# Expert weight staging reworked: w12 loads moved to the sync queue, high-part copies split per matrix, and the w2 low parts shared between two engines

A Trainium2 kernel in raw Bass, reviewed for correctness before it was run.

## The reference

~~~python
import numpy as np
import jax
import jax.numpy as jnp
def _softmax(x, axis=-1):
    return jax.nn.softmax(x, axis=axis)
def _gelu(x):
    return jax.nn.gelu(x, approximate=True)
def _silu(x):
    return jax.nn.silu(x)
def _sigmoid(x):
    return jax.nn.sigmoid(x)
def _layernorm(x, axis=-1, eps=1e-05):
    m = jnp.mean(x, axis=axis, keepdims=True)
    v = jnp.var(x, axis=axis, keepdims=True)
    return (x - m) / jnp.sqrt(v + eps)
def _scatter_add(tgt, idx, src, axis=0):
    return tgt.at[idx].add(src)
def _segment_sum(src, seg, n):
    return jax.ops.segment_sum(src, seg, n)
kernel_name = 'mk_macaron_d1_jaxref_r4_c3013c'
def setup_inputs(seed: int=0):
    np.random.seed(seed)
    _w = jnp.asarray
    def _L0_attn_setup():
        import jax, jax.numpy as jnp
        import numpy as np
        B, L, D, N, K = (4, 1024, 256, 64, 3)
        EPS = 1e-06
        def _ssm(x, win, wout, logA, Bp, Cp, logdt):
            dt = jnp.exp(logdt)
            A = -jnp.exp(logA)
            Abar = jnp.exp(A * dt)
            denom = jnp.where(jnp.abs(A) < EPS, jnp.ones_like(A), A)
            frac = jnp.where(jnp.abs(A) < EPS, dt, (Abar - 1.0) / denom)
            Bbar = frac * Bp
            u = jnp.einsum('bld,nd->bln', x, win)
            h0 = jnp.zeros((x.shape[0], win.shape[0]), x.dtype)
            def step(h, ut):
                h = h * Abar + ut * Bbar
                return (h, h * Cp)
            _, ys = jax.lax.scan(step, h0, jnp.swapaxes(u, 0, 1))
            y = jnp.swapaxes(ys, 0, 1)
            return jnp.einsum('bln,dn->bld', y, wout)
        key = jax.random.key(seed)
        ks = jax.random.split(key, 24)
        f32 = jnp.float32
        inp = {'T': jax.random.normal(ks[0], (B, L, D), f32), 'norm_scale': jnp.ones((D,), f32), 'in_w': jax.random.normal(ks[1], (2 * D, D), f32) * (1.0 / np.sqrt(D)), 'in_b': jnp.zeros((2 * D,), f32), 'dw_w': jax.random.normal(ks[2], (D, 1, K), f32) * (1.0 / np.sqrt(K)), 'dw_b': jnp.zeros((D,), f32), 'pw_w': jax.random.normal(ks[3], (D, D), f32) * (1.0 / np.sqrt(D)), 'pw_b': jnp.zeros((D,), f32), 'f_win': jax.random.normal(ks[4], (N, D), f32) * (1.0 / np.sqrt(D)), 'f_wout': jax.random.normal(ks[5], (D, N), f32) * (1.0 / np.sqrt(N)), 'f_logA': jax.random.normal(ks[6], (N,), f32) * 0.02, 'f_B': jax.random.normal(ks[7], (N,), f32) * 0.02, 'f_C': jax.random.normal(ks[8], (N,), f32) * 0.02, 'f_logdt': jnp.array(0.0, f32), 'b_win': jax.random.normal(ks[9], (N, D), f32) * (1.0 / np.sqrt(D)), 'b_wout': jax.random.normal(ks[10], (D, N), f32) * (1.0 / np.sqrt(N)), 'b_logA': jax.random.normal(ks[11], (N,), f32) * 0.02, 'b_B': jax.random.normal(ks[12], (N,), f32) * 0.02, 'b_C': jax.random.normal(ks[13], (N,), f32) * 0.02, 'b_logdt': jnp.array(0.0, f32), 'out_w': jax.random.normal(ks[14], (D, D), f32) * (1.0 / np.sqrt(D)), 'out_b': jnp.zeros((D,), f32)}
        return inp
    _L0_attn_in = _L0_attn_setup()
    def _L0_ffn_setup():
        import jax, jax.numpy as jnp
        import numpy as np
        B, S, H, I, E, K = (2, 512, 256, 512, 8, 2)
        key = jax.random.key(seed)
        k1, k2, k3, k4, k5 = jax.random.split(key, 5)
        scale_h = 1.0 / np.sqrt(H)
        scale_i = 1.0 / np.sqrt(I)
        return {'x': jax.random.normal(k1, (B, S, H), dtype=jnp.float32), 'Wg': jax.random.normal(k2, (H, E), dtype=jnp.float32) * scale_h, 'W11': jax.random.normal(k3, (E, H, I), dtype=jnp.float32) * scale_h, 'W12': jax.random.normal(k4, (E, H, I), dtype=jnp.float32) * scale_h, 'W2': jax.random.normal(k5, (E, I, H), dtype=jnp.float32) * scale_i}
    _L0_ffn_in = _L0_ffn_setup()
    _d = {'L0_attn_T': _L0_attn_in['T'], 'L0_attn_norm_scale': _L0_attn_in['norm_scale'], 'L0_attn_in_w': _L0_attn_in['in_w'], 'L0_attn_in_b': _L0_attn_in['in_b'], 'L0_attn_dw_w': _L0_attn_in['dw_w'], 'L0_attn_dw_b': _L0_attn_in['dw_b'], 'L0_attn_pw_w': _L0_attn_in['pw_w'], 'L0_attn_pw_b': _L0_attn_in['pw_b'], 'L0_attn_f_win': _L0_attn_in['f_win'], 'L0_attn_f_wout': _L0_attn_in['f_wout'], 'L0_attn_f_logA': _L0_attn_in['f_logA'], 'L0_attn_f_B': _L0_attn_in['f_B'], 'L0_attn_f_C': _L0_attn_in['f_C'], 'L0_attn_f_logdt': _L0_attn_in['f_logdt'], 'L0_attn_b_win': _L0_attn_in['b_win'], 'L0_attn_b_wout': _L0_attn_in['b_wout'], 'L0_attn_b_logA': _L0_attn_in['b_logA'], 'L0_attn_b_B': _L0_attn_in['b_B'], 'L0_attn_b_C': _L0_attn_in['b_C'], 'L0_attn_b_logdt': _L0_attn_in['b_logdt'], 'L0_attn_out_w': _L0_attn_in['out_w'], 'L0_attn_out_b': _L0_attn_in['out_b'], 'L0_ffn_Wg': _L0_ffn_in['Wg'], 'L0_ffn_W11': _L0_ffn_in['W11'], 'L0_ffn_W12': _L0_ffn_in['W12'], 'L0_ffn_W2': _L0_ffn_in['W2']}
    _x0 = _d['L0_attn_T']
    _d['L0_attn_T'] = jax.random.normal(jax.random.fold_in(jax.random.key(seed), 1), (1, 4096, 256), dtype=_x0.dtype)
    del _x0
    return _d
def reference(L0_attn_T, L0_attn_norm_scale, L0_attn_in_w, L0_attn_in_b, L0_attn_dw_w, L0_attn_dw_b, L0_attn_pw_w, L0_attn_pw_b, L0_attn_f_win, L0_attn_f_wout, L0_attn_f_logA, L0_attn_f_B, L0_attn_f_C, L0_attn_f_logdt, L0_attn_b_win, L0_attn_b_wout, L0_attn_b_logA, L0_attn_b_B, L0_attn_b_C, L0_attn_b_logdt, L0_attn_out_w, L0_attn_out_b, L0_ffn_Wg, L0_ffn_W11, L0_ffn_W12, L0_ffn_W2):
    def _L0_attn_ref(T, norm_scale, in_w, in_b, dw_w, dw_b, pw_w, pw_b, f_win, f_wout, f_logA, f_B, f_C, f_logdt, b_win, b_wout, b_logA, b_B, b_C, b_logdt, out_w, out_b):
        import jax, jax.numpy as jnp
        import numpy as np
        B, L, D, N, K = (4, 1024, 256, 64, 3)
        EPS = 1e-06
        def _ssm(x, win, wout, logA, Bp, Cp, logdt):
            dt = jnp.exp(logdt)
            A = -jnp.exp(logA)
            Abar = jnp.exp(A * dt)
            denom = jnp.where(jnp.abs(A) < EPS, jnp.ones_like(A), A)
            frac = jnp.where(jnp.abs(A) < EPS, dt, (Abar - 1.0) / denom)
            Bbar = frac * Bp
            u = jnp.einsum('bld,nd->bln', x, win)
            h0 = jnp.zeros((x.shape[0], win.shape[0]), x.dtype)
            def step(h, ut):
                h = h * Abar + ut * Bbar
                return (h, h * Cp)
            _, ys = jax.lax.scan(step, h0, jnp.swapaxes(u, 0, 1))
            y = jnp.swapaxes(ys, 0, 1)
            return jnp.einsum('bln,dn->bld', y, wout)
        rms = jnp.sqrt(jnp.mean(T * T, axis=-1, keepdims=True) + EPS)
        Tn = T / rms * norm_scale
        xz = Tn @ in_w.T + in_b
        x, z = jnp.split(xz, 2, axis=-1)
        gate = jax.nn.sigmoid(z)
        xc = jnp.swapaxes(x, 1, 2)
        xc = jax.lax.conv_general_dilated(xc, dw_w, window_strides=(1,), padding=[(K // 2, K // 2)], dimension_numbers=('NCH', 'OIH', 'NCH'), feature_group_count=D)
        xc = xc + dw_b[None, :, None]
        xc = jnp.einsum('bdl,ed->bel', xc, pw_w) + pw_b[None, :, None]
        x_conv = jnp.swapaxes(xc, 1, 2)
        y_f = _ssm(x_conv, f_win, f_wout, f_logA, f_B, f_C, f_logdt)
        y_b = _ssm(jnp.flip(x_conv, axis=1), b_win, b_wout, b_logA, b_B, b_C, b_logdt)
        y_b = jnp.flip(y_b, axis=1)
        y = (y_f + y_b) * gate
        y = y @ out_w.T + out_b
        return T + y
    def _L0_ffn_ref(x, Wg, W11, W12, W2):
        import jax, jax.numpy as jnp
        import numpy as np
        B, S, H, I, E, K = (2, 512, 256, 512, 8, 2)
        gate_scores = jax.nn.softmax(x @ Wg, axis=-1)
        topk_scores, topk_idx = jax.lax.top_k(gate_scores, K)
        topk_scores = topk_scores / (topk_scores.sum(-1, keepdims=True) + 1e-08)
        gate = jnp.einsum('bsh,ehi->bsei', x, W11)
        value = jnp.einsum('bsh,ehi->bsei', x, W12)
        fused = gate * jax.nn.sigmoid(gate) * value
        expert_out = jnp.einsum('bsei,eih->bseh', fused, W2)
        gathered = jnp.take_along_axis(expert_out, topk_idx[..., None], axis=2)
        out = jnp.sum(topk_scores[..., None] * gathered, axis=2)
        return out
    x = L0_attn_T
    x = x + 0.5 * _L0_ffn_ref(_layernorm(x, axis=-1), L0_ffn_Wg, L0_ffn_W11, L0_ffn_W12, L0_ffn_W2)
    x = x + _L0_attn_ref(_layernorm(x, axis=-1), L0_attn_norm_scale, L0_attn_in_w, L0_attn_in_b, L0_attn_dw_w, L0_attn_dw_b, L0_attn_pw_w, L0_attn_pw_b, L0_attn_f_win, L0_attn_f_wout, L0_attn_f_logA, L0_attn_f_B, L0_attn_f_C, L0_attn_f_logdt, L0_attn_b_win, L0_attn_b_wout, L0_attn_b_logA, L0_attn_b_B, L0_attn_b_C, L0_attn_b_logdt, L0_attn_out_w, L0_attn_out_b)
    x = x + 0.5 * _L0_ffn_ref(_layernorm(x, axis=-1), L0_ffn_Wg, L0_ffn_W11, L0_ffn_W12, L0_ffn_W2)
    return x
_drawn_inputs = setup_inputs
def setup_inputs(seed=0):
    import zlib
    import numpy as np
    out = dict(_drawn_inputs(seed))
    spreads = {'L0_attn_norm_scale': (1.0, 0.2),
     'L0_attn_in_b': (0.0, 0.1),
     'L0_attn_dw_b': (0.0, 0.1),
     'L0_attn_pw_b': (0.0, 0.1),
     'L0_attn_out_b': (0.0, 0.1)}
    factors = {}
    for name, (base, spread) in spreads.items():
        noise = np.random.default_rng([zlib.crc32(name.encode()), seed]).standard_normal(out[name].shape)
        drawn = base * np.exp(spread * noise) if base else spread * noise
        out[name] = jnp.asarray(drawn.astype(out[name].dtype))
    for name, factor in factors.items():
        out[name] = (out[name] * factor).astype(out[name].dtype)
    return out
~~~

## The kernel before

This version passed the check below.

Parts that the change does not touch are left out, as marked.

~~~python
from contextlib import ExitStack
import concourse.bass as bass
from concourse import mybir
F32 = mybir.dt.float32
F32R = mybir.dt.float32r
I32 = mybir.dt.int32
U32 = mybir.dt.uint32
ALU = mybir.AluOpType
ACT = mybir.ActivationFunctionType
AX = mybir.AxisListType
P = 128
L, D = 4096, 256
E, I, TOPK = 8, 512, 2
N = 64
DC, IC = D // P, I // P
NT = L // P
G = 4
CH = G * P
NCH = NT // G
ET = L * TOPK // P + E - 1
NQ = NT * TOPK
QB = 4
NQB = NQ // QB
ROWS = L + P
LN_EPS, RMS_EPS, SUM_EPS, A_EPS = 1e-5, 1e-6, 1e-8, 1e-6
C_NS, C_INB, C_DWW, C_DWB, C_PWB, C_LOGA, C_B, C_C, C_LOGDT = 0, 2, 6, 12, 14, 16, 17, 18, 19
NCOLS = 20
def build(nc, x, wg, w11, w12, w2, in_wt, pw, wint, woutt, out_wt, out_b, cols, out):
    ctx = ExitStack()
    with ctx:
        def sb(name, shape, dt=F32):
            return ctx.enter_context(nc.sbuf_tensor(name, shape, dt))
        def sem(name):
            return ctx.enter_context(nc.semaphore(name))
        xn_dram = nc.dram_tensor("xn_rows", [ROWS, D], F32, kind="Internal").ap()
        x1_dram = nc.dram_tensor("x1_rows", [ROWS, D], F32, kind="Internal").ap()
        w11_lo_dram = nc.dram_tensor("w11_lo_rows", [P, E * DC * I], F32, kind="Internal").ap()
        w12_lo_dram = nc.dram_tensor("w12_lo_rows", [P, E * DC * I], F32, kind="Internal").ap()
        w2_lo_dram = nc.dram_tensor("w2_lo_rows", [P, E * IC * D], F32, kind="Internal").ap()
        w11_hi = sb("w11_hi", [P, E * DC, I], F32R)
        w12_hi = sb("w12_hi", [P, E * DC, I], F32R)
        with nc.sbuf_tensor("x_all", [P, NT, D], F32) as x_all:
            pass
        w2_raw = x_all[:]
        w2_hi = sb("w2_hi", [P, E * IC, D], F32R)
        wg_sb = sb("wg_sb", [P, DC, E])
        inw_sb = sb("inw_sb", [P, DC, 2 * D])
# ... lines 48 to 61 left out
        ABAR, BBAR, UB, EXPA, DT, AA, ADT, DEN, RDEN, FRAC, ONE = range(11)
        with nc.sbuf_tensor("seq", [P, DC, L + 8], F32) as seq, nc.sbuf_tensor("gate", [P, DC, L], F32) as gate:
            pass
        w11_lo = sb("w11_lo", [P, E * DC * I + DC * 8], F32R)[:, 0:E * DC * I].rearrange("p (k i) -> p k i", i=I)
        w12_lo = sb("w12_lo", [P, E * DC, I], F32R)[:]
        w11_raw = seq[:].rearrange("p h l -> p (h l)")[:, 0:E * DC * I].rearrange("p (k i) -> p k i", i=I)
        w12_raw = gate[:].rearrange("p h l -> p (h l)").rearrange("p (k i) -> p k i", i=I)
        with nc.sbuf_tensor("states", [P, 2, CH], F32) as states:
            pass
        xt_hi = [sb(f"xt_hi{b}", [P, DC, P], F32R)[:] for b in range(2)]
        xt_lo = [sb(f"xt_lo{b}", [P, DC, P], F32R)[:] for b in range(2)]
        with nc.sbuf_tensor("work", [P, 7168], F32) as work:
# ... lines 74 to 111 left out
        R = [part(k * 256, NT * E) for k in range(10)]
# ... lines 113 to 124 left out
        zeros = states[:, 0, 0:D]
        w2_piece = [a[:, h, :] for a in (inw_sb, states) for h in range(2)]
        iota_i = sb("iota_i", [P, P], I32)
        bank = [ctx.enter_context(nc.psum_tensor(f"bank{k}", [P, 512], F32)) for k in range(8)]
        ps_t = bank[0:2]
        ps_p = bank[2:6]
        ps_l = bank[6]
        ps_u = bank[7]
        ps_x, ps_f = bank[0], bank[1]
        ps_g, ps_v = bank[2:4], bank[4:6]
        s_cols, s_setw, s_wg, s_attw = (sem(n) for n in ("s_cols", "s_setw", "s_wg", "s_attw"))
        s_w2 = [sem(f"s_w2_{b}") for b in range(4)]
        w2_hi_ready, w2_lo_ready, w2_lo_in = sem("w2_hi_ready"), sem("w2_lo_ready"), sem("w2_lo_in")
        w2_lo_out = [sem(f"w2_lo_out{b}") for b in range(4)]
        inw_ready = sem("inw_ready")
        pool_const, const_ready = sem("pool_const"), sem("const_ready")
        ssm_exp, ssm_step, ssm_ready, wct_done, wct_ready = (sem(n) for n in ("ssm_exp", "ssm_step", "ssm_ready", "wct_done", "wct_ready"))
        pads_out = sem("pads_out")
        w_raw = [sem(f"w_raw{b}") for b in range(2)]
        w_hi, lo11_ready, lo12_ready, lo_out, lo_in, xt_step = (sem(n) for n in ("w_hi", "lo11_ready", "lo12_ready", "lo_out", "lo_in", "xt_step"))
        x1_out = sem("x1_out")
        x_in = [sem(f"x_in{b}") for b in range(2)]
        x_out = [sem(f"x_out{b}") for b in range(2)]
        xn_out = [sem(f"xn_out{b}") for b in range(2)]
        ln_step, mv_ready, rstd_step, rstd_ready, norm_ready = (sem(n) for n in ("ln_step", "mv_ready", "rstd_step", "rstd_ready", "norm_ready"))
        tr_done, xnt_ready, logits_done, logits_copied = (sem(n) for n in ("tr_done", "xnt_ready", "logits_done", "logits_copied"))
        neg_mean, t_step = sem("neg_mean"), sem("t_step")
        kept, t_ready, res_step, res_ready = (sem(n) for n in ("kept", "t_ready", "res_step", "res_ready"))
        proj_done, xz_ready, states_in = sem("proj_done"), sem("xz_ready"), sem("states_in")
        conv_step, conv_ready, u_done, u_ready, fwd_done = (sem(n) for n in ("conv_step", "conv_ready", "u_done", "u_ready", "fwd_done"))
        bwd_done, y_done, yg_ready, o_done, x2_ready = (sem(n) for n in ("bwd_done", "y_done", "yg_ready", "o_done", "x2_ready"))
        route_step, route_exp, ranks_done, route_const, oh_ready, id_ready, score_ready, inv_used, inv_done, slots_ready = (
            sem(n) for n in ("route_step", "route_exp", "ranks_done", "route_const", "oh_ready", "id_ready", "score_ready", "inv_used", "inv_done", "slots_ready"))
        gather_idx, scatter_idx = sem("gather_idx"), sem("scatter_idx")
        xg_in = [sem(f"xg_in{p}") for p in range(2)]
        xg_tr, xt_ready, g_done, v_done, sg_ready, f_step, f_ready = (sem(n) for n in ("xg_tr", "xt_ready", "g_done", "v_done", "sg_ready", "f_step", "f_ready"))
        f_tr, ft_hi_ready, ft_ready, ye_done, ye_ready, added = (sem(n) for n in ("f_tr", "ft_hi_ready", "ft_ready", "ye_done", "ye_ready", "added"))
        block = ctx.enter_context(nc.Block())
        def rows(dram, c):
            return dram[bass.ds(c * CH, CH), :].rearrange("(j p) d -> p j d", p=P)
        RS = 40
        PAR = [(ET + 1) // 2, ET // 2]
        W2_PIECES = E * IC // 2
        @block.sync
        def _(sp):
            def load_x(c, b):
                sp.dma_start(x_all[:, bass.ds(c * G, G), :], rows(x, c)).then_inc(x_in[b], 16)
            for b in range(2):
                load_x(b, b)
            sp.dma_start(wg_sb[:], wg.rearrange("(c p) e -> p c e", p=P)).then_inc(s_wg, 16)
            with sp.Fori(0, NCH // 2 - 1) as j:
                for b in range(2):
                    sp.wait_ge(x_in[b], j * 16 + 16)
                    load_x(j * 2 + (b + 2), b)
            sp.dma_start(pw_sb, pw.rearrange("(c p) d -> p c d", p=P)).then_inc(s_setw, 16)
            sp.dma_start(wint_sb, wint.rearrange("(c p) n -> p c n", p=P)).then_inc(s_setw, 16)
            sp.dma_start(woutt_sb, woutt).then_inc(s_setw, 16)
            sp.wait_ge(const_ready, 1)
            for dram in (xn_dram, x1_dram, out):
                sp.dma_start(dram[L:ROWS, :], zeros).then_inc(pads_out, 16)
            for b in range(2):
                sp.wait_ge(xn_out[b], 16 * (NCH // 2))
            for b in range(4):
                sp.dma_start(w2_raw[:, b * NT // 4:(b + 1) * NT // 4, :], w2[b * E // 4:(b + 1) * E // 4].rearrange("e (c p) d -> p (e c) d", p=P)).then_inc(s_w2[b], 16)
            with sp.Fori(0, W2_PIECES // 4) as j:
                for b in range(4):
                    k = j * 4 + b
                    sp.wait_ge(w2_lo_ready, k + 1)
                    sp.dma_start(w2_lo_dram[:, bass.ds(k * 2 * D, 2 * D)], w2_piece[b]).then_inc(w2_lo_out[b], 16)
            sp.dma_start(x1_dram[0:L, :].rearrange("(p t) d -> p (t d)", p=P), x.rearrange("(p t) d -> p (t d)", p=P)).then_inc(x1_out, 16)
            for b in range(4):
                sp.wait_ge(w2_lo_out[b], 16 * (W2_PIECES // 4))
            sp.dma_start(inw_sb[:], in_wt.rearrange("(c p) n -> p c n", p=P)).then_inc(s_attw, 16)
            sp.dma_start(outw_sb[:], out_wt.rearrange("(c p) n -> p c n", p=P)).then_inc(s_attw, 16)
            sp.dma_start(outb_sb[:], out_b.to_broadcast([P, D])).then_inc(s_attw, 16)
            def load_w2_lo(r, e, b):
                n = e * 16 + E * 16 * r
                if not (isinstance(n, int) and n == 0):
                    sp.wait_ge(w2_lo_in, n)
                sp.dma_start(w2_lo[:, b * IC:(b + 1) * IC, :].bitcast(F32).rearrange("p c d -> p (c d)"),
                             w2_lo_dram[:, bass.ds(e * IC * D, IC * D)]).then_inc(w2_lo_in, 16)
            def first_w2_lo(r):
                sp.wait_ge(slots_ready, r + 1)
                for e in range(2):
                    load_w2_lo(r, e, e)
            def next_w2_lo(r):
                with sp.Fori(0, E // 2 - 1) as j:
                    for b in range(2):
                        used = sp.value_load(tile_ends[0:1, bass.ds(j * 2 + b, 1)], min_val=0, max_val=ET) + (r * ET + 1)
                        sp.wait_ge(ye_done, used)
                        load_w2_lo(r, j * 2 + (b + 2), b)
                sp.wait_ge(w2_lo_in, E * 16 * (r + 1))
            first_w2_lo(0)
            sp.wait_ge(lo11_ready, E)
            sp.wait_ge(lo12_ready, E)
            for e in range(E):
                for b, (lo, dram) in enumerate(((w11_lo, w11_lo_dram), (w12_lo, w12_lo_dram))):
                    sp.dma_start(dram[:, e * DC * I:(e + 1) * DC * I],
                                 lo[:, e * DC:(e + 1) * DC, :].bitcast(F32).rearrange("p k i -> p (k i)")).then_inc(lo_out, 16)
                    sp.wait_ge(lo_out, e * 32 + 16 * (b + 1))
            next_w2_lo(0)
            sp.wait_ge(added, 16 * ET)
            for b in range(2):
                sp.dma_start(xin[b], rows(x1_dram, b)).then_inc(x_in[b], 16)
            with sp.Fori(0, NCH // 2 - 1) as j:
                for b in range(2):
                    sp.wait_ge(norm_ready, j * 2 + (NCH + b + 1))
# ... lines 232 to 237 left out
            def store_x2(i, b, c, ahead):
# ... lines 239 to 243 left out
                sp.wait_ge(norm_ready, i + (2 * NCH + 1))
                sp.dma_start(rows(xn_dram, c), xn[b]).then_inc(xn_out[b], 16)
            with sp.Fori(0, NCH // 2 - 2) as j:
                for b in range(2):
                    store_x2(j * 2 + b, b, j * -2 + (NCH - 1 - b), j * -2 + (NCH - 4 - b))
# ... lines 249 to 251 left out
            for b in range(2):
                sp.wait_ge(xn_out[b], 16 * NCH)
                sp.wait_ge(x_out[b], 16 * (NCH // 2))
            sp.wait_ge(states_in, NCH)
            sp.dma_start(w11_lo.bitcast(F32).rearrange("p k i -> p (k i)"), w11_lo_dram).then_inc(lo_in, 16)
            sp.wait_ge(yg_ready, NCH)
            sp.dma_start(w12_lo.bitcast(F32).rearrange("p k i -> p (k i)"), w12_lo_dram).then_inc(lo_in, 16)
            first_w2_lo(1)
            next_w2_lo(1)
            sp.wait_ge(pads_out, 48)
            for b in range(2):
                sp.wait_ge(x_out[b], 16 * (NCH // 2))
                sp.wait_ge(xn_out[b], 16 * NCH)
            sp.wait_ge(added, 2 * 16 * ET)
        @block.gpsimd
        def _(pool):
# ... lines 268 to 287 left out
            nc.gpsimd.tensor_copy(tok_id[:].rearrange("p t k -> p (t k)"), iota_i[:, 0:NQ]).then_inc(const_ready, 1)
            def rsqrt_ln(k, b):
                pool.wait_ge(mv_ready, k + 1)
                nc.gpsimd.tensor_tensor(vars_[:, b, 0, :], mv[:, b, :, 1], ln_eps[:], ALU.add).then_inc(rstd_step, 1)
# ... lines 292 to 311 left out
            def route_consts(r):
                if r == 0:
                    pool.wait_ge(wct_ready, 1)
                else:
                    pool.wait_ge(o_done, NCH)
                nc.gpsimd.memset(before, 1.0)
# ... lines 318 to 322 left out
            def id_onehots(r):
                with pool.Fori(0, NQB // 4) as j:
                    for b in range(4):
                        s = j * 4 + b
# ... lines 327 to 329 left out
            def experts(r):
# ... lines 331 to 338 left out
                def scatter(t, p, first=False):
# ... lines 340 to 343 left out
                    nc.gpsimd.tensor_copy(idx_s[:], idx_i[:, bass.ds(t, 1)]).then_inc(scatter_idx, 1)
                    dst = x1_dram if r == 0 else out
                    pool.wait_ge(pads_out, 48)
                    pool.wait_ge(scatter_idx, done)
# ... lines 348 to 350 left out
                for b in range(2):
                    pool.wait_ge(xn_out[b], 16 * (NCH // 2) * (r + 1))
                pool.wait_ge(pads_out, 48)
                if r == 0:
                    pool.wait_ge(x1_out, 16)
                else:
                    for b in range(2):
                        pool.wait_ge(x_out[b], 16 * (NCH // 2))
                for t in range(2):
                    copy = nc.gpsimd.tensor_copy(idx_g[t][:], idx_i[:, t:t + 1])
                    if r == 0:
                        link(copy)
                    else:
                        copy.then_inc(gather_idx, 1)
                        pool.wait_ge(gather_idx, base - 1 + t)
                    nc.gpsimd.indirect_dma_start(xg[t], None, xn_dram, bass.IndirectOffsetOnAxis(ap=idx_g[t][:], axis=0)).then_inc(xg_in[t], 16)
                for t in range(2, 5):
                    gather(t, t % 2)
                scatter(0, 0, first=True)
                with pool.Fori(0, (ET - 5) // 2) as h:
                    for p in range(2):
                        gather(h * 2 + (5 + p), 1 - p)
                        scatter(h * 2 + (1 + p), 1 - p)
                for t in range(ET - 4, ET):
                    scatter(t, t % 2)
            def low_part(e):
                k = bass.ds(e * DC, DC)
                pool.wait_ge(w_hi, e + 1)
                nc.gpsimd.tensor_tensor(w12_lo[:, k, :], w12_raw[:, k, :], w12_hi[:, k, :].bitcast(F32), ALU.subtract).then_inc(lo12_ready, 1)
            for k in range(3):
                rsqrt_ln(k, k % 2)
            with pool.Fori(0, (NCH - 4) // 2) as j:
                for b in range(2):
                    rsqrt_ln(j * 2 + (b + 3), 1 - b)
                    low_part(j * 2 + b)
            rsqrt_ln(NCH - 1, 1)
            low_part(NCH - 4)
            route_consts(0)
            for e in range(NCH - 3, E):
                low_part(e)
            with pool.Fori(0, W2_PIECES // 4) as j:
                for b in range(4):
                    k = j * 4 + b
                    pool.wait_ge(w2_hi_ready, k + 1)
                    nc.gpsimd.tensor_tensor(w2_piece[b], w2_piece[b], w2_hi[:, bass.ds(k * 2, 2), :].bitcast(F32).rearrange("p c d -> p (c d)"),
                                            ALU.subtract).then_inc(w2_lo_ready, 1)
            id_onehots(0)
            experts(0)
            with pool.Fori(0, NCH // 2) as j:
                for b in range(2):
                    rsqrt_rms(j * 2 + b, b)
            pool.wait_ge(s_attw, 48)
            for b in range(2):
                residual(b, 0, b)
            with pool.Fori(0, NCH // 2 - 1) as j:
                for b in range(2):
                    rsqrt_ln(j * 2 + (b + 2 * NCH), b)
                    residual(j * 2 + (b + 2), j + 1, b)
            for b in range(2):
                rsqrt_ln(3 * NCH - 2 + b, b)
            route_consts(1)
            id_onehots(1)
            experts(1)
        @block.scalar
        def _(act):
# ... lines 416 to 420 left out
            nc.scalar.activation(ssm[:, ABAR:ABAR + 1], ssm[:, ADT:ADT + 1], ACT.Exp).then_inc(ssm_exp, 1)
            def rows_t(k, b):
                act.wait_ge(tr_done, k + 1)
                for h in range(DC):
                    last = nc.scalar.activation(xnt[b][:, h, :], ps_t[h][:], ACT.Copy)
                last.then_inc(xnt_ready, 1)
            def logits_out(n, c):
                act.wait_ge(logits_done, n + 1)
                nc.scalar.activation(logits[:, bass.ds(c * G, G), :].rearrange("p t e -> p (t e)"), ps_l[:, 0:G * E], ACT.Copy).then_inc(logits_copied, 1)
            def load_table(function):
                nc.scalar.activation(table[:], ssm[:, ONE:ONE + 1], function)
            def split_w2():
                act.wait_ge(pads_out, 48)
                for m in range(W2_PIECES // 4):
                    act.wait_ge(s_w2[m], 16)
                    for b in range(4):
                        split_w2_piece(m * 4 + b, b, m)
            def split_w2_piece(k, b, m):
                if m > 0:
                    act.wait_ge(w2_lo_out[b], m * 16)
                rows_k = w2_raw[:, 2 * k:2 * k + 2, :].rearrange("p c d -> p (c d)")
                nc.scalar.activation(w2_piece[b], rows_k, ACT.Copy)
                nc.scalar.activation(w2_hi[:, 2 * k:2 * k + 2, :].rearrange("p c d -> p (c d)"), rows_k, ACT.Copy).then_inc(w2_hi_ready, 1)
            def router_exp(r):
                act.wait_ge(route_step, r * RS + 2)
                nc.scalar.activation(R[1], R[0], ACT.Exp).then_inc(route_exp, 1)
                load_table(ACT.Sigmoid)
                if r == 0:
                    split_w2()
                scores = tok[1].rearrange("p t k -> p (t k)")
                with act.Fori(0, NQB // 4) as j:
                    for b in range(4):
                        s = j * 4 + b
                        act.wait_ge(oh_ready, s + (r * NQB + 1))
                        for q in range(QB):
                            last = nc.scalar.activation(oha[b][:, q, 1, :], eqa[b][:, q, :], ACT.Copy, scale=scores[:, bass.ds(s * QB + q, 1)])
                        last.then_inc(score_ready, 1)
            def experts(r):
                base = r * ET
                def hidden_high(t, p):
                    act.wait_ge(f_tr, t + (base + 1))
                    if not (isinstance(t, int) and t < 2):
                        act.wait_ge(ye_done, t + base)
                    nc.scalar.activation(ft_hi[p].rearrange("p c k -> p (c k)"), ps_f[:], ACT.Copy).then_inc(ft_hi_ready, 1)
                def output(t, p):
                    act.wait_ge(ye_done, t + (base + 2))
                    if not (isinstance(t, int) and t < 2):
                        act.wait_ge(added, t * 16 + 16 * (base - 1))
                    nc.scalar.activation(yb[p], ps_u[:, 0:D], ACT.Copy, scale=w_slot[:, bass.ds(t, 1)]).then_inc(ye_ready, 1)
                def tile(t, p):
                    early = t if isinstance(t, int) else ET
                    act.wait_ge(g_done, t + (base + 1))
                    if early > 1:
# ... lines 474 to 476 left out
                        hidden_high(t - 1, 1 - p)
                    if early > 1:
                        output(t - 2, p)
                act.wait_ge(slots_ready, r + 1)
                for t in range(5):
                    tile(t, t % 2)
                with act.Fori(0, (ET - 5) // 2) as h:
                    tile(h * 2 + 5, 1)
                    tile(h * 2 + 6, 0)
                hidden_high(ET - 1, (ET - 1) % 2)
                for t in range(ET - 2, ET):
                    output(t, t % 2)
            def load_w(e, b):
                k = bass.ds(e * DC, DC)
                act.dma_start(w11_raw[:, k, :], w11[bass.ds(e, 1)].rearrange("e (c p) i -> p (e c) i", p=P)).then_inc(w_raw[b], 16)
                act.dma_start(w12_raw[:, k, :], w12[bass.ds(e, 1)].rearrange("e (c p) i -> p (e c) i", p=P)).then_inc(w_raw[b], 16)
            def high_part(e, m, b):
                k = bass.ds(e * DC, DC)
                act.wait_ge(w_raw[b], m * 32 + 32)
                nc.scalar.activation(w11_hi[:, k, :], w11_raw[:, k, :], ACT.Copy)
                nc.scalar.activation(w12_hi[:, k, :], w12_raw[:, k, :], ACT.Copy).then_inc(w_hi, 1)
            def rows_out(k, b):
                act.dma_start(rows(xn_dram, k), xn[b]).then_inc(xn_out[b], 16)
            rows_t(0, 0)
            rows_out(0, 0)
            load_w(0, 0)
            load_w(1, 1)
            with act.Fori(0, NCH // 2 - 1) as j:
                for b in range(2):
                    k = j * 2 + (b + 1)
                    rows_t(k, 1 - b)
                    rows_out(k, 1 - b)
                    high_part(j * 2 + b, j, b)
                    load_w(j * 2 + (b + 2), b)
                    logits_out(j * 2 + b, j * 2 + b)
            rows_t(NCH - 1, 1)
            rows_out(NCH - 1, 1)
            high_part(NCH - 2, NCH // 2 - 1, 0)
            logits_out(NCH - 2, NCH - 2)
            high_part(NCH - 1, NCH // 2 - 1, 1)
            logits_out(NCH - 1, NCH - 1)
            router_exp(0)
            experts(0)
            def project(i, last):
                i2, b = i
                for jc in range(2 * DC):
                    if jc == DC and not last:
                        rows_t(i2 + (NCH + 1), 1 - b)
                    act.wait_ge(proj_done, i2 * (2 * DC) + (jc + 1))
                    if jc < DC:
                        nc.scalar.activation(seq[:, jc, bass.ds(i2 * CH + 2, CH)], ps_p[jc][:], ACT.Identity,
                                             bias=col[:, C_INB + jc:C_INB + jc + 1]).then_inc(xz_ready, 1)
                    else:
                        nc.scalar.activation(gate[:, jc - DC, bass.ds(i2 * CH, CH)], ps_p[jc][:], ACT.Sigmoid,
                                             bias=col[:, C_INB + jc:C_INB + jc + 1]).then_inc(xz_ready, 1)
            rows_t(NCH, 0)
            with act.Fori(0, NCH // 2 - 1) as j:
                for b in range(2):
                    project((j * 2 + b, b), False)
            project((NCH - 2, 0), False)
            project((NCH - 1, 1), True)
            def take_states(i, b, c):
                nc.scalar.activation(states[:, b, :], seq[:, 0, bass.ds(c * CH + 1, CH)], ACT.Copy).then_inc(states_in, 1)
            def norm_t(i, m, b, c):
                if not (isinstance(i, int) and i < 2):
# ... lines 542 to 547 left out
                for t in range(G):
                    last = nc.scalar.activation(t_rows[b][:, t, :], t_rows[b][:, t, :], ACT.Copy, scale=x1_rstd[:, bass.ds(c * G + t, 1)])
                last.then_inc(t_ready, 1)
            def states_ahead(i, b, c):
# ... lines 552 to 566 left out
            norm_t(3, 1, 1, NCH - 4)
            rows_t(2 * NCH, 0)
            with act.Fori(0, NCH // 2 - 2) as j:
                for b in range(2):
                    i = j * 2 + (b + 2)
                    states_ahead(j * 2 + (b + 4), b, j * -2 + (NCH - 5 - b))
                    norm_t(j * 2 + (b + 4), j + 2, b, j * -2 + (NCH - 5 - b))
                    logits_out(j * 2 + (b + NCH), j * -2 + (NCH - 1 - b))
                    rows_t(i + (2 * NCH - 1), 1 - b)
            for i in range(NCH - 2, NCH + 1):
                logits_out(i + NCH - 2, NCH + 1 - i)
                rows_t(i + 2 * NCH - 1, (i - 1) % 2)
            logits_out(2 * NCH - 1, 0)
            router_exp(1)
            experts(1)
        @block.vector
        def _(dve):
# ... lines 584 to 616 left out
            def ln_apply(k, b, src, which=0):
                dve.wait_ge(rstd_ready, k + 1)
                for t in range(G):
                    last = nc.vector.tensor_scalar(xn[b][:, t, :], src(t), mv[:, b, t, 0:1], rstd[:, b, which, t:t + 1], ALU.subtract, ALU.mult)
                last.then_inc(norm_ready, 1)
            def router(r):
# ... lines 623 to 633 left out
                for b in range(2):
                    dve.wait_ge(xn_out[b], 16 * (NCH // 2) * (r + 1))
                    if r == 1:
                        dve.wait_ge(x_out[b], 16 * (NCH // 2))
                link(nc.vector.reduce_max(s0, lg, AX.X))
                link(nc.vector.tensor_tensor(grid(R[0]), lg, over_e(s0), ALU.subtract))
                dve.wait_ge(route_exp, r + 1)
                link(nc.vector.reduce_sum(s1, grid(R[1]), AX.X))
# ... lines 642 to 670 left out
                link(nc.vector.tensor_tensor_scan(ends, ones[:, 0:E], tiles, 0.0, ALU.mult, ALU.add))
                link(nc.vector.tensor_tensor(first, ends, tiles, ALU.subtract))
                link(nc.vector.tensor_tensor(R[1], R[1], R[0], ALU.subtract))
                link(nc.vector.tensor_tensor(R[2], rank_ps, R[1], ALU.add))
                link(nc.vector.scalar_tensor_tensor(cols_(R[3]), first.unsqueeze(2).to_broadcast([P, E, NT]), float(P), cols_(R[2]), ALU.mult, ALU.add))
# ... lines 676 to 692 left out
                    place, tile_ = (flat(a)[:, q].unsqueeze(2) for a in (tok[6], tok[7]))
                    nc.vector.tensor_tensor(ohb[b], iota_row[:].unsqueeze(1).to_broadcast([P, QB, P]), place.to_broadcast([P, QB, P]), ALU.is_equal)
                    nc.vector.tensor_tensor(eqa[b], iota_row[:, 0:ET].unsqueeze(1).to_broadcast([P, QB, ET]), tile_.to_broadcast([P, QB, ET]), ALU.is_equal).then_inc(oh_ready, 1)
                for s in range(4):
                    onehots(s, s, False)
                link(nc.vector.tensor_tensor(past_end, iota_row[:, 0:ET].unsqueeze(2).to_broadcast([P, ET, E - 1]),
                                             ends[:, 0:E - 1].unsqueeze(1).to_broadcast([P, ET, E - 1]), ALU.is_ge))
                link(nc.vector.reduce_sum(past_ends, past_end, AX.X))
                nc.vector.tensor_copy(tile_ends[:], ends)
                nc.vector.tensor_copy(eid[:, 0:2], past_ends[:, 0:2])
                nc.vector.scalar_tensor_tensor(eid[:, 2:ET], past_ends[:, 0:ET - 2], float(E), past_ends[:, 2:ET], ALU.mult, ALU.add)
                link(nc.vector.tensor_scalar(eid[:, ET:ET + 2], past_ends[:, ET - 2:ET], float(E), None, ALU.mult))
                with dve.Fori(0, NQB // 4 - 1) as j:
                    for b in range(4):
                        onehots(j * 4 + (4 + b), b, True)
                dve.wait_ge(inv_done, r + 1)
                inv_id, inv_w = ps_l[:, 0:ET], ps_l[:, ET:2 * ET]
                nc.vector.tensor_copy(w_slot[:], inv_w)
                link(nc.vector.tensor_scalar(R[2][:, 0:ET], inv_id, 0.0, pad_id[:], ALU.is_equal, ALU.mult))
                nc.vector.scalar_tensor_tensor(idx_i[:], inv_id, -1.0, R[2][:, 0:ET], ALU.add, ALU.add).then_inc(slots_ready, 1)
                dve.wait_ge(slots_ready, r + 1)
                assert at[0] == (r + 1) * RS, at[0] - r * RS
            def experts(r):
                base = r * ET
                def rows_in(t, p):
                    dve.wait_ge(xg_tr, t + (base + 1))
                    hi, lo = (a[p].rearrange("p c k -> p (c k)") for a in (xt_hi, xt_lo))
                    nc.vector.tensor_copy(hi, ps_x[:, 0:D]).then_inc(xt_step, 1)
                    dve.wait_ge(xt_step, t + (base + 1))
                    nc.vector.tensor_tensor(lo, ps_x[:, 0:D], hi.bitcast(F32), ALU.subtract).then_inc(xt_ready, 1)
                def hidden_low(t, p):
                    dve.wait_ge(ft_hi_ready, t + (base + 1))
                    hi, lo = (a[p].rearrange("p c k -> p (c k)") for a in (ft_hi, ft_lo))
                    nc.vector.tensor_tensor(lo, ps_f[:], hi.bitcast(F32), ALU.subtract).then_inc(ft_ready, 1)
                def tile(t, p, first=False, last=False):
                    dve.wait_ge(sg_ready, t + (base + 1))
# ... lines 729 to 737 left out
                tile(0, 0, first=True)
                with dve.Fori(0, ET // 2 - 1) as h:
                    tile(h * 2 + 1, 1)
                    tile(h * 2 + 2, 0)
                tile(ET - 2, 1)
                tile(ET - 1, 0, last=True)
                hidden_low(ET - 1, 0)
            def stats_x(k, j, b):
                dve.wait_ge(x_in[b], j * 16 + 16)
                ln_stats(k, b, x_of(k))
            def x_of(k):
                return lambda t: x_all[:, bass.ds(k * G + t, 1), :].rearrange("p a d -> p (a d)")
            def norm_x(k, j, b):
                dve.wait_ge(tr_done, k - 1)
                dve.wait_ge(xn_out[b], j * 16)
                ln_apply(k, b, x_of(k))
            def low_part(e):
                k = bass.ds(e * DC, DC)
                dve.wait_ge(w_hi, e + 1)
                nc.vector.tensor_tensor(w11_lo[:, k, :], w11_raw[:, k, :], w11_hi[:, k, :].bitcast(F32), ALU.subtract).then_inc(lo11_ready, 1)
            for k in range(2):
                stats_x(k, 0, k)
            ln_apply(0, 0, x_of(0))
            stats_x(2, 1, 0)
            ln_apply(1, 1, x_of(1))
            stats_x(3, 1, 1)
            norm_x(2, 1, 0)
            with dve.Fori(0, NCH // 2 - 2) as j:
                for b in range(2):
                    stats_x(j * 2 + (b + 4), j + 2, b)
                    norm_x(j * 2 + (b + 3), j + (b + 1), 1 - b)
                    low_part(j * 2 + b)
            norm_x(NCH - 1, NCH // 2 - 1, 1)
            dve.wait_ge(s_setw, 48)
# ... lines 772 to 777 left out
            for e in range(NCH - 4, E):
                low_part(e)
            router(0)
            experts(0)
# ... lines 782 to 787 left out
            def convolve(c, b):
                dww = lambda h, k: col[:, C_DWW + 3 * h + k:C_DWW + 3 * h + k + 1]
                last_c = isinstance(c, int) and c == NCH - 1
                dve.wait_ge(xz_ready, NCH * 4 if last_c else c * 4 + (4 + DC))
                to = conv[b]
                for h in range(DC):
# ... lines 794 to 803 left out
            def scan_forward(c):
# ... lines 805 to 810 left out
                nc.vector.tensor_tensor_scan(here[0:N], ssm[0:N, ABAR:ABAR + 1].to_broadcast([N, CH]), here[0:N],
                                             seq[0:N, 0, bass.ds(c * CH, 1)], ALU.mult, ALU.add).then_inc(fwd_done, 1)
            dve.wait_ge(lo_out, 32 * E)
            nc.vector.memset(seq[:, :, 0:2], 0.0).then_inc(u_ready, 1)
            nc.vector.memset(seq[:, :, L + 2:L + 3], 0.0).then_inc(fwd_done, 1)
# ... lines 816 to 827 left out
            norm_x1(3, 1)
            with dve.Fori(0, NCH // 2 - 2) as j:
                for b in range(2):
                    i = j * 2 + (b + 4)
# ... lines 832 to 861 left out
            def norm_x2(i, m, b):
                dve.wait_ge(tr_done, i + (2 * NCH - 1))
                dve.wait_ge(xn_out[b], m * 16 + 16 * (NCH // 2))
                ln_apply(i + 2 * NCH, b, x2_of(b))
            dve.wait_ge(kept, 2 * NCH)
# ... lines 867 to 871 left out
            scan_backward(1, 1)
            with dve.Fori(0, NCH // 2 - 1) as j:
                for b in range(2):
                    i = j * 2 + b
# ... lines 876 to 890 left out
        def _(pe):
# ... lines 892 to 918 left out
            def router(r):
# ... lines 920 to 932 left out
                for s in range(4):
                    invert(s, s, first=(s == 0))
                with pe.Fori(0, NQB // 4 - 2) as j:
                    for b in range(4):
                        invert(j * 4 + (4 + b), b)
                for b in range(4):
                    invert(NQB - 4 + b, b, done=inv_done if b == 3 else inv_used)
            def experts(r):
                base = r * ET
# ... lines 942 to 961 left out
                def down(t, p, e):
                    pe.wait_ge(w2_lo_in, e * 16 + (16 + E * 16 * r))
                    if isinstance(t, int) and t == ET - 1:
                        pe.wait_ge(ft_ready, t + (base + 1))
# ... lines 966 to 991 left out
                if r == 0:
                    pe.wait_ge(w2_hi_ready, W2_PIECES)
                    pe.wait_ge(lo11_ready, E)
                    pe.wait_ge(lo12_ready, E)
                else:
                    pe.wait_ge(lo_in, 32)
                rows_in(0, 0, 0)
                for t in range(3):
# ... lines 1000 to 1094 left out
def kernel(**inputs):
# ... lines 1096 to 1114 left out
    ins = [nc.dram_tensor(k, v.shape, mybir.dt.from_np(v.dtype), kind="ExternalInput").ap() for k, v in arrays.items()]
    out = nc.dram_tensor("out_rows", [ROWS, D], F32, kind="ExternalOutput").ap()
# ... lines 1117 to 1120 left out
~~~

## The change

The w12 expert weights are now loaded from the sync queue, each expert behind the matching normalised chunk's store, so of the expert weights the scalar queue carries only w11 early on, beside the row stores. The rounding copies for w11 and w12 get their own semaphores, and the w12 copies are pushed later so that they do not delay the first layernorm and transpose chunks. The last four w2 low pieces move from GpSimd to the Vector engine inside the first router, to shorten GpSimd's chain before the one-hots.

~~~diff
--- before.py
+++ after.py
@@ -133,16 +133,17 @@
         ps_x, ps_f = bank[0], bank[1]
         ps_g, ps_v = bank[2:4], bank[4:6]
         s_cols, s_setw, s_wg, s_attw = (sem(n) for n in ("s_cols", "s_setw", "s_wg", "s_attw"))
         s_w2 = [sem(f"s_w2_{b}") for b in range(4)]
-        w2_hi_ready, w2_lo_ready, w2_lo_in = sem("w2_hi_ready"), sem("w2_lo_ready"), sem("w2_lo_in")
+        w2_hi_ready, w2_lo_pool, w2_lo_dve, w2_lo_in = sem("w2_hi_ready"), sem("w2_lo_pool"), sem("w2_lo_dve"), sem("w2_lo_in")
         w2_lo_out = [sem(f"w2_lo_out{b}") for b in range(4)]
         inw_ready = sem("inw_ready")
         pool_const, const_ready = sem("pool_const"), sem("const_ready")
         ssm_exp, ssm_step, ssm_ready, wct_done, wct_ready = (sem(n) for n in ("ssm_exp", "ssm_step", "ssm_ready", "wct_done", "wct_ready"))
         pads_out = sem("pads_out")
-        w_raw = [sem(f"w_raw{b}") for b in range(2)]
-        w_hi, lo11_ready, lo12_ready, lo_out, lo_in, xt_step = (sem(n) for n in ("w_hi", "lo11_ready", "lo12_ready", "lo_out", "lo_in", "xt_step"))
+        w11_in = [sem(f"w11_in{b}") for b in range(2)]
+        w12_in = [sem(f"w12_in{b}") for b in range(2)]
+        hi11_ready, hi12_ready, lo11_ready, lo12_ready, lo_out, lo_in, xt_step = (sem(n) for n in ("hi11_ready", "hi12_ready", "lo11_ready", "lo12_ready", "lo_out", "lo_in", "xt_step"))
         x1_out = sem("x1_out")
         x_in = [sem(f"x_in{b}") for b in range(2)]
         x_out = [sem(f"x_out{b}") for b in range(2)]
         xn_out = [sem(f"xn_out{b}") for b in range(2)]
@@ -164,8 +165,9 @@
             return dram[bass.ds(c * CH, CH), :].rearrange("(j p) d -> p j d", p=P)
         RS = 40
         PAR = [(ET + 1) // 2, ET // 2]
         W2_PIECES = E * IC // 2
+        W2_POOL = W2_PIECES - 4
         @block.sync
         def _(sp):
             def load_x(c, b):
                 sp.dma_start(x_all[:, bass.ds(c * G, G), :], rows(x, c)).then_inc(x_in[b], 16)
@@ -181,17 +183,21 @@
             sp.dma_start(woutt_sb, woutt).then_inc(s_setw, 16)
             sp.wait_ge(const_ready, 1)
             for dram in (xn_dram, x1_dram, out):
                 sp.dma_start(dram[L:ROWS, :], zeros).then_inc(pads_out, 16)
-            for b in range(2):
-                sp.wait_ge(xn_out[b], 16 * (NCH // 2))
+            with sp.Fori(0, E // 2) as j:
+                for b in range(2):
+                    sp.wait_ge(xn_out[b], j * 16 + 16)
+                    k = bass.ds(j * 2 * DC + b * DC, DC)
+                    sp.dma_start(w12_raw[:, k, :], w12[bass.ds(j * 2 + b, 1)].rearrange("e (c p) i -> p (e c) i", p=P)).then_inc(w12_in[b], 16)
             for b in range(4):
                 sp.dma_start(w2_raw[:, b * NT // 4:(b + 1) * NT // 4, :], w2[b * E // 4:(b + 1) * E // 4].rearrange("e (c p) d -> p (e c) d", p=P)).then_inc(s_w2[b], 16)
-            with sp.Fori(0, W2_PIECES // 4) as j:
-                for b in range(4):
-                    k = j * 4 + b
-                    sp.wait_ge(w2_lo_ready, k + 1)
-                    sp.dma_start(w2_lo_dram[:, bass.ds(k * 2 * D, 2 * D)], w2_piece[b]).then_inc(w2_lo_out[b], 16)
+            for k in range(W2_PIECES):
+                if k < W2_POOL:
+                    sp.wait_ge(w2_lo_pool, k + 1)
+                else:
+                    sp.wait_ge(w2_lo_dve, k - W2_POOL + 1)
+                sp.dma_start(w2_lo_dram[:, k * 2 * D:(k + 1) * 2 * D], w2_piece[k % 4]).then_inc(w2_lo_out[k % 4], 16)
             sp.dma_start(x1_dram[0:L, :].rearrange("(p t) d -> p (t d)", p=P), x.rearrange("(p t) d -> p (t d)", p=P)).then_inc(x1_out, 16)
             for b in range(4):
                 sp.wait_ge(w2_lo_out[b], 16 * (W2_PIECES // 4))
             sp.dma_start(inw_sb[:], in_wt.rearrange("(c p) n -> p c n", p=P)).then_inc(s_attw, 16)
@@ -374,27 +380,25 @@
                 for t in range(ET - 4, ET):
                     scatter(t, t % 2)
             def low_part(e):
                 k = bass.ds(e * DC, DC)
-                pool.wait_ge(w_hi, e + 1)
+                pool.wait_ge(hi12_ready, e + 1)
                 nc.gpsimd.tensor_tensor(w12_lo[:, k, :], w12_raw[:, k, :], w12_hi[:, k, :].bitcast(F32), ALU.subtract).then_inc(lo12_ready, 1)
-            for k in range(3):
+            for k in range(4):
                 rsqrt_ln(k, k % 2)
             with pool.Fori(0, (NCH - 4) // 2) as j:
                 for b in range(2):
-                    rsqrt_ln(j * 2 + (b + 3), 1 - b)
+                    rsqrt_ln(j * 2 + (b + 4), b)
                     low_part(j * 2 + b)
-            rsqrt_ln(NCH - 1, 1)
-            low_part(NCH - 4)
             route_consts(0)
-            for e in range(NCH - 3, E):
+            for e in range(NCH - 4, E):
                 low_part(e)
-            with pool.Fori(0, W2_PIECES // 4) as j:
+            with pool.Fori(0, W2_POOL // 4) as j:
                 for b in range(4):
                     k = j * 4 + b
                     pool.wait_ge(w2_hi_ready, k + 1)
                     nc.gpsimd.tensor_tensor(w2_piece[b], w2_piece[b], w2_hi[:, bass.ds(k * 2, 2), :].bitcast(F32).rearrange("p c d -> p (c d)"),
-                                            ALU.subtract).then_inc(w2_lo_ready, 1)
+                                            ALU.subtract).then_inc(w2_lo_pool, 1)
             id_onehots(0)
             experts(0)
             with pool.Fori(0, NCH // 2) as j:
                 for b in range(2):
@@ -445,8 +449,10 @@
                 act.wait_ge(route_step, r * RS + 2)
                 nc.scalar.activation(R[1], R[0], ACT.Exp).then_inc(route_exp, 1)
                 load_table(ACT.Sigmoid)
                 if r == 0:
+                    for e in (NCH - 2, NCH - 1):
+                        high_w12(e, e // 2, e % 2)
                     split_w2()
                 scores = tok[1].rearrange("p t k -> p (t k)")
                 with act.Fori(0, NQB // 4) as j:
                     for b in range(4):
@@ -485,37 +491,45 @@
                     tile(h * 2 + 6, 0)
                 hidden_high(ET - 1, (ET - 1) % 2)
                 for t in range(ET - 2, ET):
                     output(t, t % 2)
-            def load_w(e, b):
+            def load_w11(e, b):
                 k = bass.ds(e * DC, DC)
-                act.dma_start(w11_raw[:, k, :], w11[bass.ds(e, 1)].rearrange("e (c p) i -> p (e c) i", p=P)).then_inc(w_raw[b], 16)
-                act.dma_start(w12_raw[:, k, :], w12[bass.ds(e, 1)].rearrange("e (c p) i -> p (e c) i", p=P)).then_inc(w_raw[b], 16)
-            def high_part(e, m, b):
+                act.dma_start(w11_raw[:, k, :], w11[bass.ds(e, 1)].rearrange("e (c p) i -> p (e c) i", p=P)).then_inc(w11_in[b], 16)
+            def high_w11(e, m, b):
                 k = bass.ds(e * DC, DC)
-                act.wait_ge(w_raw[b], m * 32 + 32)
-                nc.scalar.activation(w11_hi[:, k, :], w11_raw[:, k, :], ACT.Copy)
-                nc.scalar.activation(w12_hi[:, k, :], w12_raw[:, k, :], ACT.Copy).then_inc(w_hi, 1)
+                act.wait_ge(w11_in[b], m * 16 + 16)
+                nc.scalar.activation(w11_hi[:, k, :], w11_raw[:, k, :], ACT.Copy).then_inc(hi11_ready, 1)
+            def high_w12(e, m, b):
+                k = bass.ds(e * DC, DC)
+                act.wait_ge(w12_in[b], m * 16 + 16)
+                nc.scalar.activation(w12_hi[:, k, :], w12_raw[:, k, :], ACT.Copy).then_inc(hi12_ready, 1)
             def rows_out(k, b):
                 act.dma_start(rows(xn_dram, k), xn[b]).then_inc(xn_out[b], 16)
+            def chunk(k, m, b):
+                rows_t(k, 1 - b)
+                rows_out(k, 1 - b)
+                high_w11(k - 1, m, b)
+                load_w11(k + 1, b)
+                logits_out(k - 1, k - 1)
             rows_t(0, 0)
             rows_out(0, 0)
-            load_w(0, 0)
-            load_w(1, 1)
-            with act.Fori(0, NCH // 2 - 1) as j:
-                for b in range(2):
-                    k = j * 2 + (b + 1)
-                    rows_t(k, 1 - b)
-                    rows_out(k, 1 - b)
-                    high_part(j * 2 + b, j, b)
-                    load_w(j * 2 + (b + 2), b)
-                    logits_out(j * 2 + b, j * 2 + b)
+            load_w11(0, 0)
+            load_w11(1, 1)
+            for k in (1, 2):
+                chunk(k, 0, k - 1)
+            with act.Fori(0, (NCH - 4) // 2) as j:
+                for b in range(2):
+                    chunk(j * 2 + (b + 3), j + 1, b)
+                    high_w12(j * 2 + b, j, b)
             rows_t(NCH - 1, 1)
             rows_out(NCH - 1, 1)
-            high_part(NCH - 2, NCH // 2 - 1, 0)
+            high_w11(NCH - 2, NCH // 2 - 1, 0)
             logits_out(NCH - 2, NCH - 2)
-            high_part(NCH - 1, NCH // 2 - 1, 1)
+            high_w11(NCH - 1, NCH // 2 - 1, 1)
             logits_out(NCH - 1, NCH - 1)
+            for e in (NCH - 4, NCH - 3):
+                high_w12(e, e // 2, e % 2)
             router_exp(0)
             experts(0)
             def project(i, last):
                 i2, b = i
@@ -701,8 +715,13 @@
                 nc.vector.tensor_copy(tile_ends[:], ends)
                 nc.vector.tensor_copy(eid[:, 0:2], past_ends[:, 0:2])
                 nc.vector.scalar_tensor_tensor(eid[:, 2:ET], past_ends[:, 0:ET - 2], float(E), past_ends[:, 2:ET], ALU.mult, ALU.add)
                 link(nc.vector.tensor_scalar(eid[:, ET:ET + 2], past_ends[:, ET - 2:ET], float(E), None, ALU.mult))
+                if r == 0:
+                    for k in range(W2_POOL, W2_PIECES):
+                        dve.wait_ge(w2_hi_ready, k + 1)
+                        nc.vector.tensor_tensor(w2_piece[k % 4], w2_piece[k % 4], w2_hi[:, 2 * k:2 * k + 2, :].bitcast(F32).rearrange("p c d -> p (c d)"),
+                                                ALU.subtract).then_inc(w2_lo_dve, 1)
                 with dve.Fori(0, NQB // 4 - 1) as j:
                     for b in range(4):
                         onehots(j * 4 + (4 + b), b, True)
                 dve.wait_ge(inv_done, r + 1)
@@ -752,9 +771,9 @@
                 dve.wait_ge(xn_out[b], j * 16)
                 ln_apply(k, b, x_of(k))
             def low_part(e):
                 k = bass.ds(e * DC, DC)
-                dve.wait_ge(w_hi, e + 1)
+                dve.wait_ge(hi11_ready, e + 1)
                 nc.vector.tensor_tensor(w11_lo[:, k, :], w11_raw[:, k, :], w11_hi[:, k, :].bitcast(F32), ALU.subtract).then_inc(lo11_ready, 1)
             for k in range(2):
                 stats_x(k, 0, k)
             ln_apply(0, 0, x_of(0))
~~~

## The check

The check is the build for the chip, then a run in the instruction-level simulator with its race detector on. The run must end, and the outputs must be finite and agree with the reference within bounds. The ways it can end:

A. it passes
B. a data race: two accesses to the same memory (SBUF, PSUM or DRAM) that nothing orders, a PSUM bank conflict among them
C. a semaphore race: a wait that different increments can meet, or an increment or clear that is not ordered with a wait and can change what the wait sees
D. deadlock or hang: instructions wait on each other for ever, whether the build finds the cycle, the simulator stops, or the run times out
E. NaN or inf turns up in an output or on the way
F. wrong values: finite, but they differ from the reference by more than the check allows
G. a read of memory that was never written or still holds another tile's data, or an access out of bounds
H. the build refuses the kernel: no space, an operand or instruction that the hardware rules do not allow, or a check of the builder such as low-precision accumulation
I. the chip stops the program with an error

## The review, before the run

Constants: NCH = E = 8, DC = 2, W2_PIECES = 16, W2_POOL = 12.

**w12 loads and `w12_in` (least trusted).** SP now runs four trips of two. Each does `sp.wait_ge(xn_out[b], j * 16 + 16)`, then a load of expert 2j+b that adds 16 to `w12_in[b]`. `w12_in[0]` therefore collects experts 0, 2, 4 and 6, and SP never waits on it.

The only waits are ACT's `act.wait_ge(w12_in[b], m * 16 + 16)`. ACT's order is chunk(1), chunk(2), then chunk(3) followed by `high_w12(0, 0, 0)`.
- Expert 2's load is released by `xn_out[0] >= 32`, the store issued inside chunk(2).
- The first wait for expert 0 comes after chunk(3), so nothing makes expert 0 land before expert 2's load is issued.
- ACT's wait for 16 can thus be met by a mixture of both DMAs' increments. The same holds for experts 1 and 3 on `w12_in[1]`.
- In steady state, load e+2 follows rows_out(e+2), while the wait for e follows rows_out(e+3). Every pair overlaps the same way.

The Trainium skill's DMA page says up to 16 engines finish a transfer independently, same-queue DMAs are not ordered, and each in-flight transfer needs its own semaphore. The old code obeyed this: `load_w(e+2, b)` followed `wait_ge(w_raw[b], m * 32 + 32)`. Other loads in the file do too: `load_x` waits on `x_in[b]` first, `load_w2_lo` waits on `w2_lo_in`, and the four w2 loads have four semaphores. With ordinary timing the data would probably arrive in order, so values would look right. The missing order is what a race detector reports.

**w11.** `load_w11(k + 1, b)` comes after `high_w11(k - 1, m, b)` in `chunk`, so one load is in flight per `w11_in[b]`. The waits are 16, 32, 48 and 64. Safe.

**xn_out waits on SP.** Store k+2 follows DVE's wait for store k in `norm_x`, so increments are serial. The last trip waits for 64 on both, so the w2 load over `x_all` is still protected.

**High and low parts.** `w12_lo` shares memory with `w12_raw`, and `w11_lo` with `w11_raw`. Each subtract waits for its own `hi12_ready` or `hi11_ready` at e+1, after ACT has read the raw rows. Each semaphore gets 8 increments in expert order. PE's waits on `lo11_ready` and `lo12_ready` for E also cover the high parts.

**w2 pieces.** GpSimd does k = 0..11 and DVE k = 12..15, each after `w2_hi_ready >= k+1`. SP waits for `w2_lo_pool` 1..12, then `w2_lo_dve` 1..4. ACT's reuse of a piece waits for `w2_lo_out[b] >= m*16`, so stores on one semaphore stay serial. Four stores per buffer match the final wait of 64. Piece shapes are [128, 512] on both sides.

**Deadlock.** DVE's waits for `w2_hi_ready` 13..16 need stores of pieces 8..11, which need GpSimd. GpSimd needs `hi12_ready` 7 and 8, issued by ACT right after `route_exp`, whose input DVE has already produced. DVE's first four one-hots are also done by then. GpSimd has finished `rsqrt_ln(k)` before any low part that depends on chunk k. No cycle found.

**Route counts.** The new DVE subtracts do not use `link`, so RS = 40 is undisturbed.

**Space and rules.** No SBUF or PSUM is added, and only four semaphores. All operands start at partition 0, and GpSimd touches only SBUF in the new code. The arithmetic is unchanged; only the engine for four pieces differs.

Chances: A 14%, B 8%, C 70%, D 3%, E 1%, F 1%, G 1%, H 1%, I 1%.

Forecast: C

## The result

The version failed with a semaphore race.

~~~text
SemaphoreRace: Activation (I-6649) waits for semaphore $127 w12_in0 >= 16, which can be met by SP (I-135) (incremented it to 16) and also by SP (I-135) (incremented it to 32): on hardware the wait may pass after either.
~~~

## The repair

A later version passed the same check. Against the failing version:

~~~diff
--- before.py
+++ after.py
@@ -178,23 +178,24 @@
                 for b in range(2):
                     sp.wait_ge(x_in[b], j * 16 + 16)
                     load_x(j * 2 + (b + 2), b)
             sp.dma_start(pw_sb, pw.rearrange("(c p) d -> p c d", p=P)).then_inc(s_setw, 16)
             sp.dma_start(wint_sb, wint.rearrange("(c p) n -> p c n", p=P)).then_inc(s_setw, 16)
             sp.dma_start(woutt_sb, woutt).then_inc(s_setw, 16)
             sp.wait_ge(const_ready, 1)
             for dram in (xn_dram, x1_dram, out):
                 sp.dma_start(dram[L:ROWS, :], zeros).then_inc(pads_out, 16)
-            with sp.Fori(0, E // 2) as j:
-                for b in range(2):
-                    sp.wait_ge(xn_out[b], j * 16 + 16)
-                    k = bass.ds(j * 2 * DC + b * DC, DC)
-                    sp.dma_start(w12_raw[:, k, :], w12[bass.ds(j * 2 + b, 1)].rearrange("e (c p) i -> p (e c) i", p=P)).then_inc(w12_in[b], 16)
+            for e in range(E):
+                b, m = e % 2, e // 2
+                if m > 0:
+                    sp.wait_ge(w12_in[b], 16 * m)
+                sp.wait_ge(xn_out[b], 16 * m + 16)
+                sp.dma_start(w12_raw[:, e * DC:(e + 1) * DC, :], w12[e].rearrange("(c p) i -> p c i", p=P)).then_inc(w12_in[b], 16)
             for b in range(4):
                 sp.dma_start(w2_raw[:, b * NT // 4:(b + 1) * NT // 4, :], w2[b * E // 4:(b + 1) * E // 4].rearrange("e (c p) d -> p (e c) d", p=P)).then_inc(s_w2[b], 16)
             for k in range(W2_PIECES):
                 if k < W2_POOL:
                     sp.wait_ge(w2_lo_pool, k + 1)
                 else:
                     sp.wait_ge(w2_lo_dve, k - W2_POOL + 1)
                 sp.dma_start(w2_lo_dram[:, k * 2 * D:(k + 1) * 2 * D], w2_piece[k % 4]).then_inc(w2_lo_out[k % 4], 16)
             sp.dma_start(x1_dram[0:L, :].rearrange("(p t) d -> p (t d)", p=P), x.rearrange("(p t) d -> p (t d)", p=P)).then_inc(x1_out, 16)
~~~

## Why

**The lines.** The fault is in the new loop on the sync queue:

`sp.wait_ge(xn_out[b], j * 16 + 16)`
`sp.dma_start(w12_raw[:, k, :], ...).then_inc(w12_in[b], 16)`

The loop sends experts 0, 2, 4 and 6 to `w12_in[0]` and the odd experts to `w12_in[1]`. Between two loads on one semaphore, SP waits only on the `xn_out` stores. It never waits on `w12_in`.

**The order of events.**
- On trip j=0, b=0, SP issues expert 0's load once `xn_out[0]` is 16. That load's increment takes `w12_in[0]` to 16.
- On trip j=1, b=0, SP issues expert 2's load once `xn_out[0]` is 32. The store that brings it there is `rows_out(2, 0)`, issued inside `chunk(2, 0, 1)`.
- ACT's first wait on `w12_in[0]` is in `high_w12(0, 0, 0)`: `act.wait_ge(w12_in[b], m * 16 + 16)` with m = 0. It follows `chunk(3, 1, 0)` in ACT's program, so `rows_out(2, 0)` has already been issued.
- ACT therefore releases expert 2's load without having waited for expert 0's. Both loads can be in flight when ACT waits for 16.

Those are the two increments in the message. Both carry the name `I-135` because the load is one instruction inside a `Fori`, executed on two trips. The only wait for 16 on `w12_in[0]` is the one for expert 0; the later ones ask for 32, 48 and 64.

**The older code kept the order.** There, `high_part` waited for `w_raw[b]` before `load_w(j * 2 + (b + 2), b)` put the next load on that semaphore. The w11 half still does this in `chunk`. Moving w12 to SP while its wait stayed on ACT, later in the program, removed it.

**The repair.** The curing lines are:

`if m > 0:`
`sp.wait_ge(w12_in[b], 16 * m)`

For e = 2, m is 1, so SP waits until expert 0's whole increment has arrived before it issues expert 2's load. The count cannot pass 16 before that, so once ACT's wait for 16 passes, all of expert 0's data has landed. The same holds for 32 and 48, and on `w12_in[1]`. This is a real order between the loads; the check is not merely silenced. The repaired version passed.

The rest of the diff moves the same bytes: a Python `for` in place of `Fori`, `w12[e]` in place of `bass.ds(...)`, and `16 * m + 16` in place of `j * 16 + 16`. None of it orders anything new. Unrolling does let `if m > 0` be decided while the program is built.

**Not settled.**
- It is not shown whether the same wait would build inside the `Fori` with a value of 0 on the first trip. That is not run.
- Only one pair is reported. By the code, the later trips and `w12_in[1]` have the same gap.
- No run shows wrong numbers from this version.

## On a chip

Yes, it could do harm on a chip: the Trainium skill's DMA page says that with two DMAs in flight on one semaphore, a wait can pass on the later one's early engine completions, and reports stale partitions seen that way on trn2. Here ACT could round rows of `w12_raw` that have not landed into `w12_hi`, and give wrong values with no error. How often is not shown; no chip run is given, and other work separates the load from the wait.

## The review in hindsight

The forecast was right in both letter and place. The deciding step was to set SP's loop beside ACT's order of calls: expert 2's load is released "by `xn_out[0] >= 32`, the store issued inside chunk(2)", while the first wait for expert 0 "comes after chunk(3)". From that followed a wait for 16 that a mixture of two DMAs can meet, which is the pair of increments the tool printed.

Comparison with the old `load_w` and `high_part` order, and with `load_x` and `load_w2_lo`, showed the guard that the moved loads had lost.

Two small slips do not affect the result. The old code did not give each transfer in flight its own semaphore: `load_w` put two on `w_raw[b]`, which was safe because the wait for `m * 32 + 32` counted both. The general statement that the wait for e "follows rows_out(e+3)" has no such store for expert 5, since `rows_out` ends at 7. Expert 7's load is still released by `rows_out(7)`, which ACT issues before it waits for expert 5, so the gap is there too.

## What to carry to other kernels

When a DMA moves to another engine's queue, check whether the wait that used to stand before the next DMA on the same semaphore moved with it. A consumer's later wait for the earlier DMA's count is not enough if a further DMA on that semaphore may be issued before the earlier one has landed. For each semaphore with a wait that does not count every DMA that may be in flight on it, find the line on the issuing side that makes DMA n land before DMA n+1 is issued, or that follows a wait on DMA n by another engine. If there is none, add the wait or give each load in flight its own semaphore.
